# A change to a kernel

A Trainium2 kernel in Tile for eight cores. Each change is traced through the code before it is run; then its result is given, and at the end why.

## The inputs

From the reference program:

~~~python
kernel_name = 'mk_rec_standalone_d1_rec_9885f0'
~~~

The reference program's inputs, by name, type and shape, before any split over the cores:

~~~text
r_inputs: bfloat16 [4096, 201, 64]
L0_rec_att_bn_gamma: bfloat16 [192]
L0_rec_att_bn_beta: bfloat16 [192]
L0_rec_att_bn_mean: bfloat16 [192]
L0_rec_att_bn_var: bfloat16 [192]
L0_rec_att_W1: bfloat16 [192, 128]
L0_rec_att_b1: bfloat16 [128]
L0_rec_att_W2: bfloat16 [128, 64]
L0_rec_att_b2: bfloat16 [64]
L0_rec_att_W3: bfloat16 [64, 1]
L0_rec_att_b3: bfloat16 [1]
L0_rec_din_bn_gamma: bfloat16 [128]
L0_rec_din_bn_beta: bfloat16 [128]
L0_rec_din_bn_mean: bfloat16 [128]
L0_rec_din_bn_var: bfloat16 [128]
L0_rec_din_W1: bfloat16 [128, 200]
L0_rec_din_b1: bfloat16 [200]
L0_rec_din_W2: bfloat16 [200, 80]
L0_rec_din_b2: bfloat16 [80]
L0_rec_f_W: bfloat16 [80, 1]
L0_rec_f_b: bfloat16 [1]
~~~

## The kernel

This version passes the check below.

~~~python
import concourse.tile as tile
from concourse import bass, mybir
from concourse import dve_ops
BF = mybir.dt.bfloat16
F32 = mybir.dt.float32
ALU = mybir.AluOpType
ACTF = mybir.ActivationFunctionType
NB = 512
BLK = 32
NBLK = NB // BLK
SL = 50
IB = 25
NI = NBLK * IB
CH = 4
NCH = NI // CH
EPS = 0.001
SLOPE = 0.0003
def input_shard_spec():
    return {"r_inputs": (("core_a", "core_b", "hbm"), None, None)}
def kernel(tc, ins, outs):
    nc = tc.nc
    x = ins["r_inputs"]
    P = {k[len("L0_rec_"):]: v for k, v in ins.items() if k != "r_inputs"}
    out = outs[0]
    PE = mybir.EngineType.PE
    from contextlib import ExitStack
    with ExitStack() as es:
        es.enter_context(nc.allow_non_contiguous_dma(reason="small parameter vectors"))
        es.enter_context(nc.allow_low_precision(reason="bf16 activations"))
        cst = es.enter_context(tc.sbuf_pool(name="cst", bufs=1))
        xnp = es.enter_context(tc.sbuf_pool(name="xn", bufs=NBLK))
        xtp = es.enter_context(tc.sbuf_pool(name="xt", bufs=6))
        h1p = es.enter_context(tc.sbuf_pool(name="h1", bufs=4))
        h2p = es.enter_context(tc.sbuf_pool(name="h2", bufs=6))
        aip = es.enter_context(tc.sbuf_pool(name="ai", bufs=2))
        map_ = es.enter_context(tc.sbuf_pool(name="ma", bufs=2))
        pl1 = es.enter_context(tc.psum_pool(name="pl1", bufs=2))
        pl2 = es.enter_context(tc.psum_pool(name="pl2", bufs=2))
        pz = es.enter_context(tc.psum_pool(name="pz", bufs=1))
        pw = es.enter_context(tc.psum_pool(name="pw", bufs=1))
        news = cst.tile([128, 4, 64], BF, name="news")
        nc.scalar.dma_start(out=news[:], in_=x[:, 200, :].rearrange("(n p) d -> p n d", p=128))
        w1 = cst.tile([64, 3, 128], BF, name="w1")
        nc.scalar.dma_start(out=w1[:], in_=P["att_W1"].rearrange("(c p) h -> p c h", p=64))
        av = cst.tile([64, 4, 3], BF, name="av")
        for q, n in enumerate(("gamma", "beta", "mean", "var")):
            eng = nc.scalar if q % 2 else nc.gpsimd
            eng.dma_start(out=av[:, q, :], in_=P["att_bn_" + n].rearrange("(c p) -> p c", p=64))
        b1 = cst.tile([128, 1], BF, name="b1")
        nc.gpsimd.dma_start(out=b1[:], in_=P["att_b1"].rearrange("(p o) -> p o", o=1))
        w2 = cst.tile([128, 64], BF, name="w2")
        nc.scalar.dma_start(out=w2[:], in_=P["att_W2"][:, :])
        b2 = cst.tile([128, 1], BF, name="b2")
        w3 = cst.tile([128, 2], BF, name="w3")
        nc.vector.memset(w3[:], 0.0)
        for r in range(2):
            nc.gpsimd.dma_start(out=b2[r * 64:(r + 1) * 64, :], in_=P["att_b2"].rearrange("(p o) -> p o", o=1))
            nc.gpsimd.dma_start(out=w3[r * 64:(r + 1) * 64, r:r + 1], in_=P["att_W3"][:, :])
        b3 = cst.tile([128, 1], BF, name="b3")
        nc.gpsimd.dma_start(out=b3[:], in_=P["att_b3"].rearrange("(o q) -> o q", o=1).to_broadcast([128, 1]))
        xn, xt = [None] * NBLK, [None] * NBLK
        def load(k):
            t = xnp.tile([128, SL * 64], BF, name="xn")
            nc.sync.dma_start(
                out=t[:], in_=x[k * BLK:(k + 1) * BLK, 0:200, :].rearrange("b (j s) d -> b j (s d)", j=4))
            xn[k] = t
        def flip(k):
            t = xtp.tile([128, IB, 128], BF, name="xt")
            nc.sync.dma_start_transpose(out=t[:], in_=xn[k][:])
            xt[k] = t
        load(0)
        load(1)
        ident = cst.tile([128, 128], BF, name="ident")
        nc.gpsimd.memset(ident[:], 1.0)
        nc.gpsimd.affine_select(out=ident[:], in_=ident[:], compare_op=ALU.is_equal, fill=0.0, base=0,
                                pattern=[[-1, 128]], channel_multiplier=1)
        mask = cst.tile([128, BLK], BF, name="mask")
        nc.gpsimd.memset(mask[:], 1.0)
        nc.gpsimd.affine_select(out=mask[:], in_=mask[:], compare_op=ALU.is_ge, fill=0.0, base=0,
                                pattern=[[-4, BLK]], channel_multiplier=1)
        nc.gpsimd.affine_select(out=mask[:], in_=mask[:], compare_op=ALU.is_ge, fill=0.0, base=3,
                                pattern=[[4, BLK]], channel_multiplier=-1)
        i32 = cst.tile([128, 32], F32, name="i32")
        nc.vector.tensor_reduce(out=i32[:], in_=ident[:].rearrange("p (q b) -> p b q", q=4), op=ALU.add,
                                axis=mybir.AxisListType.X)
        ind = cst.tile([128, CH, 32, 4], BF, name="ind")
        for i in range(CH):
            nc.vector.tensor_copy(out=ind[:, i, :, :], in_=i32[:].unsqueeze(2).to_broadcast([128, 32, 4]))
        half = cst.tile([128, 3], F32, name="half")
        nc.gpsimd.memset(half[:], -0.5)
        ve = cst.tile([64, 3], F32, name="ve")
        nc.gpsimd.tensor_scalar(out=ve[:], in0=av[:, 3, :], scalar1=EPS, scalar2=1.0, op0=ALU.add, op1=ALU.mult)
        sc = cst.tile([64, 3], F32, name="sc")
        nc.gpsimd.tensor_tensor(out=sc[:], in0=ve[:], in1=half[0:64, :], op=ALU.pow)
        nc.vector.tensor_mul(out=sc[:], in0=sc[:], in1=av[:, 0, :])
        sh = cst.tile([64, 3], F32, name="sh")
        nc.vector.tensor_mul(out=sh[:], in0=sc[:], in1=av[:, 2, :])
        nc.vector.tensor_sub(out=sh[:], in0=av[:, 1, :], in1=sh[:])
        w1f = cst.tile([64, 3, 128], F32, name="w1f")
        nc.vector.tensor_copy(out=w1f[:], in_=w1[:])
        ws_ = cst.tile([64, 3, 128], F32, name="ws_")
        for c in range(3):
            nc.vector.tensor_scalar(out=ws_[:, c, :], in0=w1f[:, c, :], scalar1=sc[:, c:c + 1], scalar2=None, op0=ALU.mult)
        aw = cst.tile([128, 128], BF, name="aw")
        bw = cst.tile([64, 128], BF, name="bw")
        nc.vector.tensor_sub(out=aw[0:64, :], in0=ws_[:, 0, :], in1=ws_[:, 1, :])
        nc.vector.tensor_add(out=bw[:], in0=ws_[:, 1, :], in1=ws_[:, 2, :])
        nc.gpsimd.dma_start(out=aw[64:128, :], in_=aw[0:64, :])
        b2f = cst.tile([128, 1], F32, name="b2f")
        nc.vector.tensor_copy(out=b2f[:], in_=b2[:])
        b3f = cst.tile([128, 1], F32, name="b3f")
        nc.vector.tensor_copy(out=b3f[:], in_=b3[:])
        newst = cst.tile([64, NB], BF, name="newst")
        pn = pl2.tile([64, NB], BF, name="p2")
        for n in range(4):
            nc.tensor.transpose(pn[:, n * 128:(n + 1) * 128], news[:, n, :], ident[:])
        nc.vector.tensor_copy(out=newst[:], in_=pn[:])
        pc0 = pz.tile([128, 1], F32, name="z")
        for c in range(3):
            nc.tensor.matmul(pc0[:], w1f[:, c, :], sh[:, c:c + 1], start=c == 0, stop=c == 2)
        const = cst.tile([128, 1], F32, name="const")
        nc.vector.tensor_add(out=const[:], in0=pc0[:], in1=b1[:])
        pc = pl2.tile([128, NB], F32, name="p2")
        nc.tensor.matmul(pc[:], bw[:], newst[:], start=True, stop=True)
        cc = cst.tile([128, NB], F32, name="cc")
        nc.vector.tensor_scalar(out=cc[:], in0=pc[:], scalar1=const[:, 0:1], scalar2=None, op0=ALU.add)
        ccx = cst.tile([128, NBLK, BLK, 4], F32, name="ccx")
        for k in range(NBLK):
            (nc.vector if k < 2 else nc.gpsimd).tensor_copy(
                out=ccx[:, k, :, :], in_=cc[:, k * BLK:(k + 1) * BLK].unsqueeze(2).to_broadcast([128, BLK, 4]))
        chl = cst.tile([128, NBLK, 4, BLK], BF, name="chl")
        ccv = cc[:].rearrange("h (k b) -> h k b", b=BLK)
        for r in range(2):
            nc.vector.tensor_copy(out=chl[:, :, 2 * r, :], in_=ccv)
            nc.vector.tensor_sub(out=chl[:, :, 2 * r + 1, :], in0=ccv, in1=chl[:, :, 2 * r, :])
        ce = cst.tile([128, NBLK, 128], BF, name="ce")
        for g in range(2):
            pe_ = pl1.tile([128, 8, 128], BF, name="p1")
            for k in range(8):
                nc.tensor.transpose(pe_[:, k, :], chl[:, g * 8 + k, :, :].rearrange("h a b -> h (a b)"), ident[:])
            nc.vector.tensor_copy(out=ce[:, g * 8:(g + 1) * 8, :], in_=pe_[:])
        flip(0)
        for k in range(2, NBLK):
            load(k)
            flip(k - 1)
        flip(NBLK - 1)
        dv = cst.tile([64, 4, 2], BF, name="dv")
        for q, n in enumerate(("gamma", "beta", "mean", "var")):
            nc.gpsimd.dma_start(out=dv[:, q, :], in_=P["din_bn_" + n].rearrange("(c p) -> p c", p=64))
        d1 = cst.tile([64, 2, 200], BF, name="d1")
        nc.gpsimd.dma_start(out=d1[:], in_=P["din_W1"].rearrange("(c p) h -> p c h", p=64))
        db1 = cst.tile([100, 2], BF, name="db1")
        nc.gpsimd.dma_start(out=db1[:], in_=P["din_b1"].rearrange("(c p) -> p c", p=100))
        d2 = cst.tile([100, 2, 80], BF, name="d2")
        nc.gpsimd.dma_start(out=d2[:], in_=P["din_W2"].rearrange("(c p) h -> p c h", p=100))
        db2 = cst.tile([80, 1], BF, name="db2")
        nc.gpsimd.dma_start(out=db2[:], in_=P["din_b2"].rearrange("(p o) -> p o", o=1))
        fw = cst.tile([80, 1], BF, name="fw")
        nc.gpsimd.dma_start(out=fw[:], in_=P["f_W"][:, :])
        fb = cst.tile([1, 1], BF, name="fb")
        nc.gpsimd.dma_start(out=fb[:], in_=P["f_b"].rearrange("(p o) -> p o", o=1))
        dve_ = cst.tile([64, 2], F32, name="dve_")
        nc.gpsimd.tensor_scalar(out=dve_[:], in0=dv[:, 3, :], scalar1=EPS, scalar2=1.0, op0=ALU.add, op1=ALU.mult)
        dsc = cst.tile([64, 2], F32, name="dsc")
        nc.gpsimd.tensor_tensor(out=dsc[:], in0=dve_[:], in1=half[0:64, 0:2], op=ALU.pow)
        nc.gpsimd.tensor_mul(out=dsc[:], in0=dsc[:], in1=dv[:, 0, :])
        dsh = cst.tile([64, 2], F32, name="dsh")
        nc.gpsimd.tensor_mul(out=dsh[:], in0=dsc[:], in1=dv[:, 2, :])
        nc.gpsimd.tensor_sub(out=dsh[:], in0=dv[:, 1, :], in1=dsh[:])
        d1f = cst.tile([64, 2, 200], F32, name="d1f")
        nc.gpsimd.tensor_copy(out=d1f[:], in_=d1[:])
        du = cst.tile([128, 200], BF, name="du")
        dn = cst.tile([64, 200], BF, name="dn")
        nc.gpsimd.tensor_scalar(out=du[0:64, :], in0=d1[:, 0, :], scalar1=dsc[:, 0:1], scalar2=1.0, op0=ALU.mult, op1=ALU.mult)
        nc.gpsimd.tensor_scalar(out=dn[:], in0=d1[:, 1, :], scalar1=dsc[:, 1:2], scalar2=1.0, op0=ALU.mult, op1=ALU.mult)
        nc.gpsimd.dma_start(out=du[64:128, :], in_=du[0:64, :])
        ust = cst.tile([128, NB], BF, name="ust")
        h1s, h2s = {}, {}
        zt, mas, wst = {}, {}, {}
        def segs(c):
            i = c * CH
            while i < (c + 1) * CH:
                k = i // IB
                e = min((c + 1) * CH, (k + 1) * IB)
                yield k, i - k * IB, e - i, i - c * CH
                i = e
        def l1(c):
            p = pl1.tile([128, 2, CH * 128], F32, name="p1")
            onact = c % 3 == 2
            for k, i0, n, o in segs(c):
                for r in range(2):
                    rs = slice(r * 64, (r + 1) * 64)
                    dst = p[:, r, o * 128:(o + n) * 128]
                    nc.tensor.matmul(dst, aw[rs, :], xt[k][rs, i0:i0 + n, :], start=True, stop=not onact)
                if onact:
                    for r in range(2):
                        rs = slice(r * 64, (r + 1) * 64)
                        dst = p[:, r, o * 128:(o + n) * 128]
                        nc.tensor.matmul(dst, ce[rs, k, :], ind[rs, 0:n, :, :], start=False, stop=True)
            h = h1p.tile([128, 2, CH * 128], BF, name="h1")
            if onact:
                nc.scalar.activation(out=h[:], in_=p[:], func=ACTF.Relu)
            else:
                for k, i0, n, o in segs(c):
                    sl = slice(o * 128, (o + n) * 128)
                    ss = list(segs(c))
                    rr = [slice(0, 2)] if len(ss) == 1 else [slice(0, 1), slice(1, 2)]
                    for r in rr:
                        m = (r.stop - r.start) * n
                        nc.vector.custom_op(
                            dve_ops.TENSOR_ADD_SAT,
                            out=h[:, r, sl].rearrange("p r (i q) -> p (r i) q", q=128),
                            in0=p[:, r, sl].rearrange("p r (i q) -> p (r i) q", q=128),
                            in1=ccx[:, k, :, :].rearrange("h b j -> h (b j)").unsqueeze(1).to_broadcast([128, m, 128]),
                            s0=3.4028234663852886e38, s1=0.0)
            h1s[c] = h
        def l2(c):
            p = pl2.tile([128, CH * 128], F32, name="p2")
            for r in range(2):
                nc.tensor.matmul(p[r * 64:(r + 1) * 64, :], w2[:], h1s[c][:, r, :], start=True, stop=True)
            h = h2p.tile([128, CH * 128], BF, name="h2")
            nc.scalar.activation(out=h[:], in_=p[:], func=ACTF.Relu, bias=b2f[:, 0:1])
            h2s[c] = h
        def l3(gi):
            k, i = divmod(gi, IB)
            c, o = divmod(gi, CH)
            if i == 0:
                zt[k] = pz.tile([128, SL], F32, name="z")
            nc.tensor.matmul(zt[k][:, 2 * i:2 * i + 2], h2s[c][:, o * 128:(o + 1) * 128], w3[:], start=True, stop=True)
            if i == IB - 1:
                a = aip.tile([128, SL], F32, name="ai")
                nc.scalar.activation(out=a[:], in_=zt[k][:], func=ACTF.Sigmoid, bias=b3f[:, 0:1])
                m = map_.tile([128, SL, BLK], BF, name="ma")
                nc.gpsimd.tensor_tensor(out=m[:], in0=mask[:].unsqueeze(1).to_broadcast([128, SL, BLK]),
                                        in1=a[:].unsqueeze(2).to_broadcast([128, SL, BLK]), op=ALU.mult)
                mas[k] = m
        def wsum(k, i):
            if i == 0:
                wst[k] = pw.tile([128, 2, BLK], F32, name="w")
            w = wst[k]
            nc.tensor.matmul(w[:], xn[k][:, i * 128:(i + 1) * 128], mas[k][:, 2 * i:2 * i + 2, :],
                             start=i == 0, stop=i == IB - 1)
            if i == IB - 1:
                for r in range(2):
                    rs = slice(r * 64, (r + 1) * 64)
                    nc.vector.tensor_copy(out=ust[rs, k * BLK:(k + 1) * BLK], in_=w[rs, r, :])
        G = 2
        zp = wp = 0
        ready = {}
        rnd = 0
        with tc.manual_schedule(engines={PE, mybir.EngineType.Activation, mybir.EngineType.DVE}):
            while wp < NI:
                g = rnd * G
                for c in range(g, g + G):
                    if c < NCH:
                        l1(c)
                for c in range(g - G, g):
                    if 0 <= c < NCH:
                        l2(c)
                n = 0
                while zp < NI and zp // CH < g - G and n < 12:
                    l3(zp)
                    zp += 1
                    n += 1
                    if zp % IB == 0:
                        ready[zp // IB - 1] = rnd
                        break
                n = 0
                while wp < NI and ready.get(wp // IB, rnd) + 2 < rnd and n < 12:
                    wsum(*divmod(wp, IB))
                    wp += 1
                    n += 1
                    if wp % IB == 0:
                        break
                rnd += 1
        pb = pz.tile([100, 2], F32, name="z")
        for m in range(2):
            for c in range(2):
                nc.tensor.matmul(pb[:, m:m + 1], d1f[:, c, m * 100:(m + 1) * 100], dsh[:, c:c + 1], start=c == 0, stop=c == 1)
        bd1 = cst.tile([100, 2], F32, name="bd1")
        nc.vector.tensor_add(out=bd1[:], in0=pb[:], in1=db1[:])
        bd2 = cst.tile([80, 1], F32, name="bd2")
        nc.vector.tensor_copy(out=bd2[:], in_=db2[:])
        fbf = cst.tile([1, 1], F32, name="fbf")
        nc.vector.tensor_copy(out=fbf[:], in_=fb[:])
        a1 = cst.tile([100, 2, NB], BF, name="a1")
        t1 = cst.tile([100, 2, NB], F32, name="t1")
        for m in range(2):
            pd = pl2.tile([100, NB], F32, name="p2")
            ms = slice(m * 100, (m + 1) * 100)
            nc.tensor.matmul(pd[:], du[:, ms], ust[:], start=True, stop=False)
            nc.tensor.matmul(pd[:], dn[:, ms], newst[:], start=False, stop=True)
            nc.scalar.activation(out=t1[:, m, :], in_=pd[:], func=ACTF.Identity, bias=bd1[:, m:m + 1])
            nc.vector.scalar_tensor_tensor(out=a1[:, m, :], in0=t1[:, m, :], scalar=SLOPE, in1=t1[:, m, :],
                                           op0=ALU.mult, op1=ALU.max)
        pd2 = pw.tile([80, NB], F32, name="w")
        for m in range(2):
            nc.tensor.matmul(pd2[:], d2[:, m, :], a1[:, m, :], start=m == 0, stop=m == 1)
        t2 = cst.tile([80, NB], F32, name="t2")
        nc.scalar.activation(out=t2[:], in_=pd2[:], func=ACTF.Identity, bias=bd2[:, 0:1])
        a2 = cst.tile([80, NB], BF, name="a2")
        nc.vector.scalar_tensor_tensor(out=a2[:], in0=t2[:], scalar=SLOPE, in1=t2[:], op0=ALU.mult, op1=ALU.max)
        pd3 = pz.tile([1, NB], F32, name="z")
        nc.tensor.matmul(pd3[:], fw[:], a2[:], start=True, stop=True)
        y = cst.tile([1, NB], BF, name="y")
        nc.scalar.activation(out=y[:], in_=pd3[:], func=ACTF.Sigmoid, bias=fbf[:, 0:1])
        every = cst.tile([1, 8, NB], BF, name="every")
        with tc.collective(replica_groups=[list(range(8))], shared_outs=[every[:]], sems=1) as co:
            (recv,) = co.sems
            inc = co.remote_dma_broadcast_einops(every[:], y[:], remote_sem=recv, repeat="R p f -> S p R f")
            co.wait_inc(recv, inc, acquire=[every[:]])
        nc.sync.dma_start(out=out[:, :].rearrange("(p f) o -> p (f o)", p=1), in_=every[:].rearrange("p r f -> p (r f)"))
~~~

## The check

Each version is built for the chip and then run in the instruction-level simulator with its race detector on. The run must end, and the outputs must be finite and agree with the reference within bounds. A version can fail by a data race, a semaphore race, a deadlock, NaN or inf, wrong values, a read of memory that it has not written, or a refusal by the build. The simulator fills memory that was never written with NaN and refuses most reads of bytes that still belong to an earlier tile. Tile gives a tile its slot at its first write; tiles of one tag take their slots in the order in which the code first writes them, while other ready work may be reordered; a deadlock over slots is found when the kernel is built.

## Change 1, to the kernel above

~~~diff
--- before.py
+++ after.py
@@ -1,3 +1,4 @@
+from contextlib import ExitStack
 import concourse.tile as tile
 from concourse import bass, mybir
 from concourse import dve_ops
@@ -5,6 +6,7 @@
 F32 = mybir.dt.float32
 ALU = mybir.AluOpType
 ACTF = mybir.ActivationFunctionType
+ENG = mybir.EngineType
 NB = 512
 BLK = 32
 NBLK = NB // BLK
@@ -13,137 +15,164 @@
 NI = NBLK * IB
 CH = 4
 NCH = NI // CH
+G = 2
 EPS = 0.001
 SLOPE = 0.0003
+BIG = 3.4028234663852886e38
 def input_shard_spec():
     return {"r_inputs": (("core_a", "core_b", "hbm"), None, None)}
+def col(v):
+    return v.rearrange("(p o) -> p o", o=1)
 def kernel(tc, ins, outs):
     nc = tc.nc
     x = ins["r_inputs"]
     P = {k[len("L0_rec_"):]: v for k, v in ins.items() if k != "r_inputs"}
     out = outs[0]
-    PE = mybir.EngineType.PE
-    from contextlib import ExitStack
     with ExitStack() as es:
         es.enter_context(nc.allow_non_contiguous_dma(reason="small parameter vectors"))
         es.enter_context(nc.allow_low_precision(reason="bf16 activations"))
         cst = es.enter_context(tc.sbuf_pool(name="cst", bufs=1))
         xnp = es.enter_context(tc.sbuf_pool(name="xn", bufs=NBLK))
-        xtp = es.enter_context(tc.sbuf_pool(name="xt", bufs=6))
-        h1p = es.enter_context(tc.sbuf_pool(name="h1", bufs=4))
-        h2p = es.enter_context(tc.sbuf_pool(name="h2", bufs=6))
+        xtp = es.enter_context(tc.sbuf_pool(name="xt", bufs=5))
+        h1p = es.enter_context(tc.sbuf_pool(name="h1", bufs=5))
+        h2p = es.enter_context(tc.sbuf_pool(name="h2", bufs=4))
         aip = es.enter_context(tc.sbuf_pool(name="ai", bufs=2))
-        map_ = es.enter_context(tc.sbuf_pool(name="ma", bufs=2))
-        pl1 = es.enter_context(tc.psum_pool(name="pl1", bufs=2))
-        pl2 = es.enter_context(tc.psum_pool(name="pl2", bufs=2))
-        pz = es.enter_context(tc.psum_pool(name="pz", bufs=1))
-        pw = es.enter_context(tc.psum_pool(name="pw", bufs=1))
+        map_ = es.enter_context(tc.sbuf_pool(name="ma", bufs=3))
+        psp = es.enter_context(tc.psum_pool(name="psp", bufs=1))
+        p1 = psp.tile([128, 4, 512], F32, name="p1")
+        p2 = psp.tile([128, 2, 512], F32, name="p2")
+        zw = psp.tile([128, 2, 512], F32, name="zw")
+        xn, xt = [None] * NBLK, [None] * NBLK
+        def xsrc(k):
+            return x[k * BLK:(k + 1) * BLK, 0:200, :].rearrange("b (j s) d -> b j (s d)", j=4)
+        xn[0] = xnp.tile([128, SL * 64], BF, name="xn")
+        cuts = [0, 8, 16, 25]
+        for a, b in zip(cuts, cuts[1:]):
+            nc.sync.dma_start(out=xn[0][:, a * 128:b * 128], in_=xsrc(0)[:, :, a * 128:b * 128])
+        def load(k):
+            xn[k] = xnp.tile([128, SL * 64], BF, name="xn")
+            nc.sync.dma_start(out=xn[k][:], in_=xsrc(k))
+        def flip(k):
+            xt[k] = xtp.tile([128, IB, 128], BF, name="xt")
+            nc.sync.dma_start_transpose(out=xt[k][:], in_=xn[k][:])
+        vr = cst.tile([4, 192], BF, name="vr")
+        w1 = cst.tile([128, 3, 128], BF, name="w1")
         news = cst.tile([128, 4, 64], BF, name="news")
+        nc.scalar.dma_start(out=vr[3:4, :], in_=P["att_bn_var"].rearrange("(o p) -> o p", o=1))
+        nc.gpsimd.dma_start(out=vr[0:1, :], in_=P["att_bn_gamma"].rearrange("(o p) -> o p", o=1))
+        nc.scalar.dma_start(out=w1[0:64], in_=P["att_W1"].rearrange("(c p) h -> p c h", p=64))
+        nc.gpsimd.dma_start(out=vr[1:2, :], in_=P["att_bn_beta"].rearrange("(o p) -> o p", o=1))
+        nc.scalar.dma_start(out=w1[64:128], in_=P["att_W1"].rearrange("(c p) h -> p c h", p=64))
+        nc.gpsimd.dma_start(out=vr[2:3, :], in_=P["att_bn_mean"].rearrange("(o p) -> o p", o=1))
         nc.scalar.dma_start(out=news[:], in_=x[:, 200, :].rearrange("(n p) d -> p n d", p=128))
-        w1 = cst.tile([64, 3, 128], BF, name="w1")
-        nc.scalar.dma_start(out=w1[:], in_=P["att_W1"].rearrange("(c p) h -> p c h", p=64))
-        av = cst.tile([64, 4, 3], BF, name="av")
-        for q, n in enumerate(("gamma", "beta", "mean", "var")):
-            eng = nc.scalar if q % 2 else nc.gpsimd
-            eng.dma_start(out=av[:, q, :], in_=P["att_bn_" + n].rearrange("(c p) -> p c", p=64))
+        nc.scalar.preload_act_table_set("sigmoid_and_others")
+        load(1)
+        load(2)
         b1 = cst.tile([128, 1], BF, name="b1")
-        nc.gpsimd.dma_start(out=b1[:], in_=P["att_b1"].rearrange("(p o) -> p o", o=1))
+        nc.scalar.dma_start(out=b1[:], in_=col(P["att_b1"]))
         w2 = cst.tile([128, 64], BF, name="w2")
         nc.scalar.dma_start(out=w2[:], in_=P["att_W2"][:, :])
         b2 = cst.tile([128, 1], BF, name="b2")
-        w3 = cst.tile([128, 2], BF, name="w3")
-        nc.vector.memset(w3[:], 0.0)
+        w3 = cst.tile([128, 1], BF, name="w3")
         for r in range(2):
-            nc.gpsimd.dma_start(out=b2[r * 64:(r + 1) * 64, :], in_=P["att_b2"].rearrange("(p o) -> p o", o=1))
-            nc.gpsimd.dma_start(out=w3[r * 64:(r + 1) * 64, r:r + 1], in_=P["att_W3"][:, :])
+            nc.scalar.dma_start(out=b2[r * 64:(r + 1) * 64, :], in_=col(P["att_b2"]))
+            nc.scalar.dma_start(out=w3[r * 64:(r + 1) * 64, :], in_=P["att_W3"][:, :])
         b3 = cst.tile([128, 1], BF, name="b3")
-        nc.gpsimd.dma_start(out=b3[:], in_=P["att_b3"].rearrange("(o q) -> o q", o=1).to_broadcast([128, 1]))
-        xn, xt = [None] * NBLK, [None] * NBLK
-        def load(k):
-            t = xnp.tile([128, SL * 64], BF, name="xn")
-            nc.sync.dma_start(
-                out=t[:], in_=x[k * BLK:(k + 1) * BLK, 0:200, :].rearrange("b (j s) d -> b j (s d)", j=4))
-            xn[k] = t
-        def flip(k):
-            t = xtp.tile([128, IB, 128], BF, name="xt")
-            nc.sync.dma_start_transpose(out=t[:], in_=xn[k][:])
-            xt[k] = t
-        load(0)
-        load(1)
+        nc.scalar.dma_start(out=b3[:], in_=P["att_b3"].rearrange("(o q) -> o q", o=1).to_broadcast([128, 1]))
+        flip(1)
+        for k in range(3, NBLK):
+            load(k)
+            flip(k - 1)
+        flip(NBLK - 1)
         ident = cst.tile([128, 128], BF, name="ident")
-        nc.gpsimd.memset(ident[:], 1.0)
+        nc.vector.memset(ident[:], 1.0)
         nc.gpsimd.affine_select(out=ident[:], in_=ident[:], compare_op=ALU.is_equal, fill=0.0, base=0,
                                 pattern=[[-1, 128]], channel_multiplier=1)
-        mask = cst.tile([128, BLK], BF, name="mask")
-        nc.gpsimd.memset(mask[:], 1.0)
-        nc.gpsimd.affine_select(out=mask[:], in_=mask[:], compare_op=ALU.is_ge, fill=0.0, base=0,
-                                pattern=[[-4, BLK]], channel_multiplier=1)
-        nc.gpsimd.affine_select(out=mask[:], in_=mask[:], compare_op=ALU.is_ge, fill=0.0, base=3,
-                                pattern=[[4, BLK]], channel_multiplier=-1)
+        half = cst.tile([128, 3], F32, name="half")
+        nc.vector.memset(half[:], -0.5)
+        mask = cst.tile([128, 16], BF, name="mask")
+        nc.vector.memset(mask[:], 1.0)
+        xt[0] = xtp.tile([128, IB, 128], BF, name="xt")
+        for q, (a, b) in enumerate(zip(cuts, cuts[1:])):
+            for (c0, c1, bank, eng) in ((a, min(b, a + 8), q, q % 2), (a + 8, b, 3, 1)):
+                if c1 <= c0:
+                    continue
+                pt = p1[:, bank, :].bitcast(BF).rearrange("p (i q) -> p i q", q=128)
+                for i in range(c0, c1):
+                    nc.tensor.transpose(pt[:, i - c0, :], xn[0][:, i * 128:(i + 1) * 128], ident[:])
+                if eng:
+                    nc.scalar.copy(out=xt[0][:, c0:c1, :], in_=pt[:, 0:c1 - c0, :])
+                else:
+                    nc.vector.tensor_copy(out=xt[0][:, c0:c1, :], in_=pt[:, 0:c1 - c0, :])
+        pv = zw[:, 0, 0:64].bitcast(BF)
+        for c in range(3):
+            for r in range(2):
+                nc.tensor.transpose(pv[r * 64:(r + 1) * 64, 4 * c:4 * c + 4], vr[:, c * 64:(c + 1) * 64],
+                                    ident[0:4, 0:4])
+        av = cst.tile([128, 3, 4], F32, name="av")
+        nc.vector.tensor_copy(out=av[:], in_=pv[:, 0:12].rearrange("p (c q) -> p c q", q=4))
+        ve = cst.tile([128, 3], F32, name="ve")
+        nc.vector.tensor_scalar(out=ve[:], in0=av[:, :, 3], scalar1=EPS, scalar2=None, op0=ALU.add)
+        sc = cst.tile([128, 3], F32, name="sc")
+        nc.gpsimd.tensor_tensor(out=sc[:], in0=ve[:], in1=half[:], op=ALU.pow)
+        nc.vector.tensor_mul(out=sc[:], in0=sc[:], in1=av[:, :, 0])
+        tb = cst.tile([128, 128], F32, name="tb")
+        nc.vector.tensor_scalar(out=tb[:], in0=w1[:, 1, :], scalar1=sc[:, 1:2], scalar2=None, op0=ALU.mult)
+        aw = cst.tile([128, 128], BF, name="aw")
+        nc.vector.scalar_tensor_tensor(out=aw[:], in0=w1[:, 0, :], scalar=sc[:, 0:1], in1=tb[:], op0=ALU.mult, op1=ALU.subtract)
+        bw = cst.tile([64, 128], BF, name="bw")
+        nc.vector.scalar_tensor_tensor(out=bw[:], in0=w1[0:64, 2, :], scalar=sc[0:64, 2:3], in1=tb[0:64, :], op0=ALU.mult, op1=ALU.add)
+        sh = cst.tile([128, 3], F32, name="sh")
+        nc.vector.tensor_mul(out=sh[:], in0=sc[:], in1=av[:, :, 2])
+        nc.vector.tensor_sub(out=sh[:], in0=av[:, :, 1], in1=sh[:])
+        w1f = cst.tile([64, 3, 128], F32, name="w1f")
+        nc.gpsimd.tensor_copy(out=w1f[:], in_=w1[0:64])
+        newst = cst.tile([64, NB], BF, name="newst")
+        pn = p2[0:64, 0, 0:256].bitcast(BF)
+        for n in range(4):
+            nc.tensor.transpose(pn[:, n * 128:(n + 1) * 128], news[:, n, :], ident[:])
+        nc.vector.tensor_copy(out=newst[:], in_=pn)
+        pc0 = zw[:, 1, 0:1]
+        for c in range(3):
+            nc.tensor.matmul(pc0, w1f[:, c, :], sh[0:64, c:c + 1], start=c == 0, stop=c == 2)
+        const = cst.tile([128, 1], F32, name="const")
+        nc.vector.tensor_add(out=const[:], in0=pc0, in1=b1[:])
+        pc = p2[:, 1, :]
+        nc.tensor.matmul(pc, bw[:], newst[:], start=True, stop=True)
+        ccx = cst.tile([128, NBLK, BLK, 4], F32, name="ccx")
+        pcv = pc.rearrange("h (k b) -> h k b", b=BLK)
+        nc.vector.tensor_scalar(out=ccx[:, 0], in0=pcv[:, 0, :].unsqueeze(2).to_broadcast([128, BLK, 4]),
+                                scalar1=const[:, 0:1], scalar2=None, op0=ALU.add)
+        nc.scalar.activation(out=ccx[:, 1:].rearrange("h k b j -> h (k b) j"),
+                             in_=pc[:, BLK:].unsqueeze(2).to_broadcast([128, NB - BLK, 4]),
+                             func=ACTF.Identity, bias=const[:, 0:1])
+        chl = cst.tile([128, NBLK, 4, BLK], BF, name="chl")
+        ce = cst.tile([128, NBLK, 128], BF, name="ce")
+        for q, (a, b) in enumerate(((0, 1), (1, 8), (8, 16))):
+            v = nc.vector if q == 0 else nc.gpsimd
+            for r in range(2):
+                v.tensor_copy(out=chl[:, a:b, 2 * r, :], in_=ccx[:, a:b, :, 0])
+                v.tensor_sub(out=chl[:, a:b, 2 * r + 1, :], in0=ccx[:, a:b, :, 0], in1=chl[:, a:b, 2 * r, :])
+            pe_ = zw[:, q % 2, :].bitcast(BF).rearrange("p (k h) -> p k h", h=128)
+            for k in range(a, b):
+                nc.tensor.transpose(pe_[:, k - a, :], chl[:, k].rearrange("h a b -> h (a b)"), ident[:])
+            (nc.vector.tensor_copy if q == 0 else nc.scalar.copy)(out=ce[:, a:b, :], in_=pe_[:, 0:b - a, :])
         i32 = cst.tile([128, 32], F32, name="i32")
         nc.vector.tensor_reduce(out=i32[:], in_=ident[:].rearrange("p (q b) -> p b q", q=4), op=ALU.add,
                                 axis=mybir.AxisListType.X)
         ind = cst.tile([128, CH, 32, 4], BF, name="ind")
         for i in range(CH):
-            nc.vector.tensor_copy(out=ind[:, i, :, :], in_=i32[:].unsqueeze(2).to_broadcast([128, 32, 4]))
-        half = cst.tile([128, 3], F32, name="half")
-        nc.gpsimd.memset(half[:], -0.5)
-        ve = cst.tile([64, 3], F32, name="ve")
-        nc.gpsimd.tensor_scalar(out=ve[:], in0=av[:, 3, :], scalar1=EPS, scalar2=1.0, op0=ALU.add, op1=ALU.mult)
-        sc = cst.tile([64, 3], F32, name="sc")
-        nc.gpsimd.tensor_tensor(out=sc[:], in0=ve[:], in1=half[0:64, :], op=ALU.pow)
-        nc.vector.tensor_mul(out=sc[:], in0=sc[:], in1=av[:, 0, :])
-        sh = cst.tile([64, 3], F32, name="sh")
-        nc.vector.tensor_mul(out=sh[:], in0=sc[:], in1=av[:, 2, :])
-        nc.vector.tensor_sub(out=sh[:], in0=av[:, 1, :], in1=sh[:])
-        w1f = cst.tile([64, 3, 128], F32, name="w1f")
-        nc.vector.tensor_copy(out=w1f[:], in_=w1[:])
-        ws_ = cst.tile([64, 3, 128], F32, name="ws_")
-        for c in range(3):
-            nc.vector.tensor_scalar(out=ws_[:, c, :], in0=w1f[:, c, :], scalar1=sc[:, c:c + 1], scalar2=None, op0=ALU.mult)
-        aw = cst.tile([128, 128], BF, name="aw")
-        bw = cst.tile([64, 128], BF, name="bw")
-        nc.vector.tensor_sub(out=aw[0:64, :], in0=ws_[:, 0, :], in1=ws_[:, 1, :])
-        nc.vector.tensor_add(out=bw[:], in0=ws_[:, 1, :], in1=ws_[:, 2, :])
-        nc.gpsimd.dma_start(out=aw[64:128, :], in_=aw[0:64, :])
+            nc.gpsimd.tensor_copy(out=ind[:, i, :, :], in_=i32[:].unsqueeze(2).to_broadcast([128, 32, 4]))
+        for r in range(2):
+            m = mask[r * 64:(r + 1) * 64, :]
+            nc.gpsimd.affine_select(out=m, in_=m, compare_op=ALU.is_ge, fill=0.0, base=0,
+                                    pattern=[[-4, 16]], channel_multiplier=1)
+            nc.gpsimd.affine_select(out=m, in_=m, compare_op=ALU.is_ge, fill=0.0, base=3,
+                                    pattern=[[4, 16]], channel_multiplier=-1)
         b2f = cst.tile([128, 1], F32, name="b2f")
-        nc.vector.tensor_copy(out=b2f[:], in_=b2[:])
+        nc.gpsimd.tensor_copy(out=b2f[:], in_=b2[:])
         b3f = cst.tile([128, 1], F32, name="b3f")
-        nc.vector.tensor_copy(out=b3f[:], in_=b3[:])
-        newst = cst.tile([64, NB], BF, name="newst")
-        pn = pl2.tile([64, NB], BF, name="p2")
-        for n in range(4):
-            nc.tensor.transpose(pn[:, n * 128:(n + 1) * 128], news[:, n, :], ident[:])
-        nc.vector.tensor_copy(out=newst[:], in_=pn[:])
-        pc0 = pz.tile([128, 1], F32, name="z")
-        for c in range(3):
-            nc.tensor.matmul(pc0[:], w1f[:, c, :], sh[:, c:c + 1], start=c == 0, stop=c == 2)
-        const = cst.tile([128, 1], F32, name="const")
-        nc.vector.tensor_add(out=const[:], in0=pc0[:], in1=b1[:])
-        pc = pl2.tile([128, NB], F32, name="p2")
-        nc.tensor.matmul(pc[:], bw[:], newst[:], start=True, stop=True)
-        cc = cst.tile([128, NB], F32, name="cc")
-        nc.vector.tensor_scalar(out=cc[:], in0=pc[:], scalar1=const[:, 0:1], scalar2=None, op0=ALU.add)
-        ccx = cst.tile([128, NBLK, BLK, 4], F32, name="ccx")
-        for k in range(NBLK):
-            (nc.vector if k < 2 else nc.gpsimd).tensor_copy(
-                out=ccx[:, k, :, :], in_=cc[:, k * BLK:(k + 1) * BLK].unsqueeze(2).to_broadcast([128, BLK, 4]))
-        chl = cst.tile([128, NBLK, 4, BLK], BF, name="chl")
-        ccv = cc[:].rearrange("h (k b) -> h k b", b=BLK)
-        for r in range(2):
-            nc.vector.tensor_copy(out=chl[:, :, 2 * r, :], in_=ccv)
-            nc.vector.tensor_sub(out=chl[:, :, 2 * r + 1, :], in0=ccv, in1=chl[:, :, 2 * r, :])
-        ce = cst.tile([128, NBLK, 128], BF, name="ce")
-        for g in range(2):
-            pe_ = pl1.tile([128, 8, 128], BF, name="p1")
-            for k in range(8):
-                nc.tensor.transpose(pe_[:, k, :], chl[:, g * 8 + k, :, :].rearrange("h a b -> h (a b)"), ident[:])
-            nc.vector.tensor_copy(out=ce[:, g * 8:(g + 1) * 8, :], in_=pe_[:])
-        flip(0)
-        for k in range(2, NBLK):
-            load(k)
-            flip(k - 1)
-        flip(NBLK - 1)
+        nc.gpsimd.tensor_copy(out=b3f[:], in_=b3[:])
         dv = cst.tile([64, 4, 2], BF, name="dv")
         for q, n in enumerate(("gamma", "beta", "mean", "var")):
             nc.gpsimd.dma_start(out=dv[:, q, :], in_=P["din_bn_" + n].rearrange("(c p) -> p c", p=64))
@@ -154,15 +183,15 @@
         d2 = cst.tile([100, 2, 80], BF, name="d2")
         nc.gpsimd.dma_start(out=d2[:], in_=P["din_W2"].rearrange("(c p) h -> p c h", p=100))
         db2 = cst.tile([80, 1], BF, name="db2")
-        nc.gpsimd.dma_start(out=db2[:], in_=P["din_b2"].rearrange("(p o) -> p o", o=1))
+        nc.gpsimd.dma_start(out=db2[:], in_=col(P["din_b2"]))
         fw = cst.tile([80, 1], BF, name="fw")
         nc.gpsimd.dma_start(out=fw[:], in_=P["f_W"][:, :])
         fb = cst.tile([1, 1], BF, name="fb")
-        nc.gpsimd.dma_start(out=fb[:], in_=P["f_b"].rearrange("(p o) -> p o", o=1))
-        dve_ = cst.tile([64, 2], F32, name="dve_")
-        nc.gpsimd.tensor_scalar(out=dve_[:], in0=dv[:, 3, :], scalar1=EPS, scalar2=1.0, op0=ALU.add, op1=ALU.mult)
+        nc.gpsimd.dma_start(out=fb[:], in_=col(P["f_b"]))
+        dvv = cst.tile([64, 2], F32, name="dvv")
+        nc.gpsimd.tensor_scalar(out=dvv[:], in0=dv[:, 3, :], scalar1=EPS, scalar2=1.0, op0=ALU.add, op1=ALU.mult)
         dsc = cst.tile([64, 2], F32, name="dsc")
-        nc.gpsimd.tensor_tensor(out=dsc[:], in0=dve_[:], in1=half[0:64, 0:2], op=ALU.pow)
+        nc.gpsimd.tensor_tensor(out=dsc[:], in0=dvv[:], in1=half[0:64, 0:2], op=ALU.pow)
         nc.gpsimd.tensor_mul(out=dsc[:], in0=dsc[:], in1=dv[:, 0, :])
         dsh = cst.tile([64, 2], F32, name="dsh")
         nc.gpsimd.tensor_mul(out=dsh[:], in0=dsc[:], in1=dv[:, 2, :])
@@ -174,9 +203,13 @@
         nc.gpsimd.tensor_scalar(out=du[0:64, :], in0=d1[:, 0, :], scalar1=dsc[:, 0:1], scalar2=1.0, op0=ALU.mult, op1=ALU.mult)
         nc.gpsimd.tensor_scalar(out=dn[:], in0=d1[:, 1, :], scalar1=dsc[:, 1:2], scalar2=1.0, op0=ALU.mult, op1=ALU.mult)
         nc.gpsimd.dma_start(out=du[64:128, :], in_=du[0:64, :])
+        bd2 = cst.tile([80, 1], F32, name="bd2")
+        nc.gpsimd.tensor_copy(out=bd2[:], in_=db2[:])
+        fbf = cst.tile([1, 1], F32, name="fbf")
+        nc.gpsimd.tensor_copy(out=fbf[:], in_=fb[:])
+        bd1 = cst.tile([100, 2], F32, name="bd1")
         ust = cst.tile([128, NB], BF, name="ust")
-        h1s, h2s = {}, {}
-        zt, mas, wst = {}, {}, {}
+        h1s, h2s, mas = {}, {}, {}
         def segs(c):
             i = c * CH
             while i < (c + 1) * CH:
@@ -185,125 +218,134 @@
                 yield k, i - k * IB, e - i, i - c * CH
                 i = e
         def l1(c):
-            p = pl1.tile([128, 2, CH * 128], F32, name="p1")
-            onact = c % 3 == 2
-            for k, i0, n, o in segs(c):
+            ss = list(segs(c))
+            act = {0: 1, 1: 0, 2: None}[c % 3]
+            pb = [p1[:, (c % 2) * 2 + r, :] for r in range(2)]
+            for k, i0, n, o in ss:
                 for r in range(2):
                     rs = slice(r * 64, (r + 1) * 64)
-                    dst = p[:, r, o * 128:(o + n) * 128]
-                    nc.tensor.matmul(dst, aw[rs, :], xt[k][rs, i0:i0 + n, :], start=True, stop=not onact)
-                if onact:
-                    for r in range(2):
-                        rs = slice(r * 64, (r + 1) * 64)
-                        dst = p[:, r, o * 128:(o + n) * 128]
-                        nc.tensor.matmul(dst, ce[rs, k, :], ind[rs, 0:n, :, :], start=False, stop=True)
+                    nc.tensor.matmul(pb[r][:, o * 128:(o + n) * 128], aw[rs, :], xt[k][rs, i0:i0 + n, :],
+                                     start=True, stop=act != r)
+                if act is not None:
+                    rs = slice(act * 64, (act + 1) * 64)
+                    nc.tensor.matmul(pb[act][:, o * 128:(o + n) * 128], ce[rs, k, :], ind[rs, 0:n, :, :],
+                                     start=False, stop=True)
             h = h1p.tile([128, 2, CH * 128], BF, name="h1")
-            if onact:
-                nc.scalar.activation(out=h[:], in_=p[:], func=ACTF.Relu)
-            else:
-                for k, i0, n, o in segs(c):
-                    sl = slice(o * 128, (o + n) * 128)
-                    ss = list(segs(c))
-                    rr = [slice(0, 2)] if len(ss) == 1 else [slice(0, 1), slice(1, 2)]
-                    for r in rr:
-                        m = (r.stop - r.start) * n
-                        nc.vector.custom_op(
-                            dve_ops.TENSOR_ADD_SAT,
-                            out=h[:, r, sl].rearrange("p r (i q) -> p (r i) q", q=128),
-                            in0=p[:, r, sl].rearrange("p r (i q) -> p (r i) q", q=128),
-                            in1=ccx[:, k, :, :].rearrange("h b j -> h (b j)").unsqueeze(1).to_broadcast([128, m, 128]),
-                            s0=3.4028234663852886e38, s1=0.0)
             h1s[c] = h
-        def l2(c):
-            p = pl2.tile([128, CH * 128], F32, name="p2")
-            for r in range(2):
-                nc.tensor.matmul(p[r * 64:(r + 1) * 64, :], w2[:], h1s[c][:, r, :], start=True, stop=True)
-            h = h2p.tile([128, CH * 128], BF, name="h2")
-            nc.scalar.activation(out=h[:], in_=p[:], func=ACTF.Relu, bias=b2f[:, 0:1])
-            h2s[c] = h
+            def addrelu(o_ap, i_ap, k, n):
+                nc.vector.custom_op(
+                    dve_ops.TENSOR_ADD_SAT,
+                    out=o_ap.rearrange("p (i q) -> p i q", q=128), in0=i_ap.rearrange("p (i q) -> p i q", q=128),
+                    in1=ccx[:, k].rearrange("h b j -> h (b j)").unsqueeze(1).to_broadcast([128, n, 128]),
+                    s0=BIG, s1=0.0)
+            if act is None and len(ss) == 1:
+                b0 = (c % 2) * 2
+                addrelu(h[:].rearrange("p r f -> p (r f)"), p1[:, b0:b0 + 2, :].rearrange("p r f -> p (r f)"),
+                        ss[0][0], 2 * CH)
+                return
+            for r in range(2):
+                if act == r:
+                    nc.scalar.activation(out=h[:, r, :], in_=pb[r], func=ACTF.Relu)
+                else:
+                    for k, i0, n, o in ss:
+                        sl = slice(o * 128, (o + n) * 128)
+                        addrelu(h[:, r, sl], pb[r][:, sl], k, n)
+        def l2(cs):
+            for q, c in enumerate(cs):
+                for r in range(2):
+                    nc.tensor.matmul(p2[r * 64:(r + 1) * 64, q, :], w2[:], h1s[c][:, r, :], start=True, stop=True)
+            h = h2p.tile([128, G, CH * 128], BF, name="h2")
+            nc.scalar.activation(out=h[:, 0:len(cs), :], in_=p2[:, 0:len(cs), :], func=ACTF.Relu, bias=b2f[:, 0:1])
+            for q, c in enumerate(cs):
+                h2s[c] = h[:, q, :]
         def l3(gi):
             k, i = divmod(gi, IB)
             c, o = divmod(gi, CH)
-            if i == 0:
-                zt[k] = pz.tile([128, SL], F32, name="z")
-            nc.tensor.matmul(zt[k][:, 2 * i:2 * i + 2], h2s[c][:, o * 128:(o + 1) * 128], w3[:], start=True, stop=True)
+            for r in range(2):
+                rs = slice(r * 64, (r + 1) * 64)
+                nc.tensor.matmul(zw[:, r, i:i + 1], h2s[c][rs, o * 128:(o + 1) * 128], w3[rs, :],
+                                 start=i == 0, stop=True, skip_group_check=True)
             if i == IB - 1:
-                a = aip.tile([128, SL], F32, name="ai")
-                nc.scalar.activation(out=a[:], in_=zt[k][:], func=ACTF.Sigmoid, bias=b3f[:, 0:1])
-                m = map_.tile([128, SL, BLK], BF, name="ma")
-                nc.gpsimd.tensor_tensor(out=m[:], in0=mask[:].unsqueeze(1).to_broadcast([128, SL, BLK]),
-                                        in1=a[:].unsqueeze(2).to_broadcast([128, SL, BLK]), op=ALU.mult)
+                a = aip.tile([128, IB, 2], F32, name="ai")
+                nc.scalar.activation(out=a[:].rearrange("p i r -> p r i"), in_=zw[:, :, 0:IB], func=ACTF.Sigmoid,
+                                     bias=b3f[:, 0:1])
+                m = map_.tile([128, SL, 16], BF, name="ma")
+                v = nc.vector if k == NBLK - 1 else nc.gpsimd
+                v.tensor_tensor(out=m[:], in0=mask[:].unsqueeze(1).to_broadcast([128, SL, 16]),
+                                in1=a[:].rearrange("p i r -> p (i r)").unsqueeze(2).to_broadcast([128, SL, 16]),
+                                op=ALU.mult)
                 mas[k] = m
         def wsum(k, i):
-            if i == 0:
-                wst[k] = pw.tile([128, 2, BLK], F32, name="w")
-            w = wst[k]
-            nc.tensor.matmul(w[:], xn[k][:, i * 128:(i + 1) * 128], mas[k][:, 2 * i:2 * i + 2, :],
-                             start=i == 0, stop=i == IB - 1)
+            for r in range(2):
+                rs = slice(r * 64, (r + 1) * 64)
+                nc.tensor.matmul(zw[:, r, 64:96], xn[k][rs, i * 128:(i + 1) * 128],
+                                 mas[k][rs, 2 * i:2 * i + 2, :],
+                                 start=i == 0 and k == NBLK - 1, stop=i == IB - 1, skip_group_check=True)
             if i == IB - 1:
                 for r in range(2):
                     rs = slice(r * 64, (r + 1) * 64)
-                    nc.vector.tensor_copy(out=ust[rs, k * BLK:(k + 1) * BLK], in_=w[rs, r, :])
-        G = 2
+                    nc.vector.tensor_copy(
+                        out=ust[rs, k * BLK:(k + 1) * BLK].rearrange("d (r b) -> d r b", r=2),
+                        in_=zw[rs, :, 64 + 16 * r:80 + 16 * r])
+        a1 = cst.tile([100, 2, NB], BF, name="a1")
+        a2 = cst.tile([80, NB], BF, name="a2")
+        y = cst.tile([1, NB], BF, name="y")
+        def din_bias():
+            for m in range(2):
+                for c in range(2):
+                    nc.tensor.matmul(p1[0:100, 3, m:m + 1], d1f[:, c, m * 100:(m + 1) * 100], dsh[:, c:c + 1],
+                                     start=c == 0, stop=c == 1)
+            nc.vector.tensor_add(out=bd1[:], in0=p1[0:100, 3, 0:2], in1=db1[:])
+        def din(lo, hi):
+            s, n = slice(lo, hi), hi - lo
+            for m in range(2):
+                ms = slice(m * 100, (m + 1) * 100)
+                pd = p1[0:100, m, 0:n]
+                nc.tensor.matmul(pd, dn[:, ms], newst[:, s], start=True, stop=False)
+                nc.tensor.matmul(pd, du[:, ms], ust[:, s], start=False, stop=True)
+                nc.scalar.activation(out=a1[:, m, s], in_=pd, func=ACTF.Prelu, bias=bd1[:, m:m + 1], alpha=SLOPE)
+            for m in range(2):
+                nc.tensor.matmul(p1[0:80, 2, 0:n], d2[:, m, :], a1[:, m, s], start=m == 0, stop=m == 1)
+            nc.scalar.activation(out=a2[:, s], in_=p1[0:80, 2, 0:n], func=ACTF.Prelu, bias=bd2[:, 0:1], alpha=SLOPE)
+            nc.tensor.matmul(p1[0:1, 3, 0:n], fw[:], a2[:, s], start=True, stop=True)
+            nc.scalar.activation(out=y[:, s], in_=p1[0:1, 3, 0:n], func=ACTF.Sigmoid, bias=fbf[:, 0:1])
         zp = wp = 0
         ready = {}
         rnd = 0
-        with tc.manual_schedule(engines={PE, mybir.EngineType.Activation, mybir.EngineType.DVE}):
+        biased = False
+        with tc.manual_schedule(engines={ENG.PE, ENG.Activation, ENG.DVE}):
             while wp < NI:
                 g = rnd * G
-                for c in range(g, g + G):
-                    if c < NCH:
-                        l1(c)
-                for c in range(g - G, g):
-                    if 0 <= c < NCH:
-                        l2(c)
+                for c in range(g, min(g + G, NCH)):
+                    l1(c)
+                cs = [c for c in range(g - G, g) if 0 <= c < NCH]
+                if cs:
+                    l2(cs)
+                if g >= NCH and not biased:
+                    din_bias()
+                    biased = True
+                n = 0
+                while wp < NI and ready.get(wp // IB, rnd) + 1 < rnd and n < 12:
+                    wsum(*divmod(wp, IB))
+                    wp += 1
+                    n += 1
+                    if wp % IB == 0:
+                        if wp == NI - IB:
+                            assert biased
+                            din(0, NB - BLK)
+                        break
                 n = 0
                 while zp < NI and zp // CH < g - G and n < 12:
+                    if zp % IB == 0 and wp < (zp // IB - 1) * IB:
+                        break
                     l3(zp)
                     zp += 1
                     n += 1
                     if zp % IB == 0:
                         ready[zp // IB - 1] = rnd
                         break
-                n = 0
-                while wp < NI and ready.get(wp // IB, rnd) + 2 < rnd and n < 12:
-                    wsum(*divmod(wp, IB))
-                    wp += 1
-                    n += 1
-                    if wp % IB == 0:
-                        break
                 rnd += 1
-        pb = pz.tile([100, 2], F32, name="z")
-        for m in range(2):
-            for c in range(2):
-                nc.tensor.matmul(pb[:, m:m + 1], d1f[:, c, m * 100:(m + 1) * 100], dsh[:, c:c + 1], start=c == 0, stop=c == 1)
-        bd1 = cst.tile([100, 2], F32, name="bd1")
-        nc.vector.tensor_add(out=bd1[:], in0=pb[:], in1=db1[:])
-        bd2 = cst.tile([80, 1], F32, name="bd2")
-        nc.vector.tensor_copy(out=bd2[:], in_=db2[:])
-        fbf = cst.tile([1, 1], F32, name="fbf")
-        nc.vector.tensor_copy(out=fbf[:], in_=fb[:])
-        a1 = cst.tile([100, 2, NB], BF, name="a1")
-        t1 = cst.tile([100, 2, NB], F32, name="t1")
-        for m in range(2):
-            pd = pl2.tile([100, NB], F32, name="p2")
-            ms = slice(m * 100, (m + 1) * 100)
-            nc.tensor.matmul(pd[:], du[:, ms], ust[:], start=True, stop=False)
-            nc.tensor.matmul(pd[:], dn[:, ms], newst[:], start=False, stop=True)
-            nc.scalar.activation(out=t1[:, m, :], in_=pd[:], func=ACTF.Identity, bias=bd1[:, m:m + 1])
-            nc.vector.scalar_tensor_tensor(out=a1[:, m, :], in0=t1[:, m, :], scalar=SLOPE, in1=t1[:, m, :],
-                                           op0=ALU.mult, op1=ALU.max)
-        pd2 = pw.tile([80, NB], F32, name="w")
-        for m in range(2):
-            nc.tensor.matmul(pd2[:], d2[:, m, :], a1[:, m, :], start=m == 0, stop=m == 1)
-        t2 = cst.tile([80, NB], F32, name="t2")
-        nc.scalar.activation(out=t2[:], in_=pd2[:], func=ACTF.Identity, bias=bd2[:, 0:1])
-        a2 = cst.tile([80, NB], BF, name="a2")
-        nc.vector.scalar_tensor_tensor(out=a2[:], in0=t2[:], scalar=SLOPE, in1=t2[:], op0=ALU.mult, op1=ALU.max)
-        pd3 = pz.tile([1, NB], F32, name="z")
-        nc.tensor.matmul(pd3[:], fw[:], a2[:], start=True, stop=True)
-        y = cst.tile([1, NB], BF, name="y")
-        nc.scalar.activation(out=y[:], in_=pd3[:], func=ACTF.Sigmoid, bias=fbf[:, 0:1])
+            din(NB - BLK, NB)
         every = cst.tile([1, 8, NB], BF, name="every")
         with tc.collective(replica_groups=[list(range(8))], shared_outs=[every[:]], sems=1) as co:
             (recv,) = co.sems
~~~

### Trace

1. The diff, hunk by hunk.
   - Header: names `ENG`, `G`, `BIG` and `col`.
   - Pools: `xt` goes 6→5, `h1` 4→5, `h2` 6→4 and `ma` 2→3. Four PSUM pools become the fixed tiles `p1` (4 banks), `p2` (2) and `zw` (2).
   - Loads: `xn[0]` arrives in three pieces. Batch-norm rows go to `vr`, and `w1` is doubled over 128 partitions. `flip(1)` and the loop up to `flip(NBLK - 1)` move up.
   - Setup: `xt[0]` is built by PE transposes through `p1`. `av`, `aw`, `bw`, `ccx`, `chl`, `ce` and the half masks are recomputed.
   - Main: `l1` takes one half on ACT, `l2` works on a pair of chunks, `l3` writes `zw[:, r, 0:25]`, and `wsum` writes `zw[:, r, 64:96]`.
   - Tail: `din_bias` and `din` use `p1`, partly inside the loop.

2. PSUM space: 4+2+2 = 8 banks of 2 KiB, which is exactly what exists. Each tile is fp32 with 512 columns per bank, and the bf16 views stay inside a bank (8 transposes × 128 × 2 B = 2 KiB). This fits.

3. `xt[0]` transposes, with cuts 0, 8, 16, 25. Pieces 0–8 and 8–16 use banks 0 and 1. The piece 16–25 splits into 16–24 in bank 2 and 24–25 in bank 3. For the first two pieces `c1 <= c0` skips the second tuple. All 25 blocks are written, from an `xn[0]` whose three DMAs cover columns 0–3200.

4. Parameters. `vr` rows 0–3 are each filled by a DMA, and the six transposes place [64,4] at columns 4c of both partition halves, so `av[:, c, q]` is complete. `aw` = w1[0]·sc0 − w1[1]·sc1 and `bw` = w1[2]·sc2 + w1[1]·sc1 match the old formulas. `w3` is now [128,1] with both halves loaded, so dropping its memset leaves no unwritten bytes.

5. Do the shared `zw` banks break accumulation? `l3` has `start=i == 0`, and `wsum` starts only for k = 15. The Trainium skill's PSUM page says a first matmul clears the written-bits of the whole bank in the quadrants it writes, leaving the data. `wsum(k)` with no start therefore needs `l3(k+1, 0)` before it, and `l3(k+2, 0)` only after it ends. Running the rounds:
   - R5: `zp`=25, ready[0]=5.
   - R6: `zp`=37, so `l3(1,0)` has run.
   - R7: `wsum(0)` starts. R9: `wp`=25, and only then does `l3` of block 2 start.
   - R30: `wp`=200 and `zp`=225, which is R5 shifted by 25 rounds.
   - R51: `zp`=400. R52: `wp`=375 and `din(0, 480)`. R53: `wsum(15, 0)` with start. R55: `wp`=400.

   The guard `wp < (zp // IB - 1) * IB` holds the second condition. Block 15 starts its own groups in both banks. The sums are sound.

6. Do row tiles meet in one bank? In `l1`, `l3` and `wsum`, half r always goes to a bank reserved for r, so the two halves write different banks. This closes it for these three.

7. `wsum` geometry: the rows of half r hold 16 batches × 4. The output is two positions × 64 dims by two positions × 16 batches. The copy takes `zw[rs, :, 64 + 16 * r:80 + 16 * r]`, the diagonal, with the bank as batch half. That fills all 32 batch columns of `ust`.

8. `h2` slots: four pair tiles. Round R+1's activation needs the pair from four earlier to be finished, so `zp` ≥ 8(R−3) after round R. From step 5, R5 gives 25 ≥ 16, R8 gives 50 ≥ 40 and R11 gives 75 ≥ 64. `zp` trails the available 8(R−1) by at most 7, below the allowed 16. `h1` holds at most 4 live tiles in 5 slots. Neither blocks.

9. `ma` and `ai`: at most two or three blocks overlap; `wsum` frees the `ma` tiles in order, and the mask multiply that follows the sigmoid frees the `ai` tiles. `din_bias` at R50 reuses `p1` bank 3 after chunk 99 is evacuated, an access on the same tile that Tile orders. `assert biased` holds at R52.

10. `xt` slots: `xtp` has `bufs=5`, and every tile carries `name="xt"`, so all share one tag. In which order are they first written? In code order:
    - `flip(1)`, then `for k in range(3, NBLK): load(k); flip(k - 1)`, which gives `flip(2)` to `flip(14)`;
    - then `flip(NBLK - 1)`, which is `flip(15)`;
    - only afterwards `xt[0] = xtp.tile(...)` and its first write by the copies from `pt`.

    `xt[0]` is the sixteenth tile of the tag. The old code ran `flip(0)` first.

11. Can `flip(6)` get a slot? `flip(1)` to `flip(5)` take all five. `flip(6)` needs `xt[1]` released, which follows its last reader. `xt[1]` is read by `l1(6)` (i = 24..27, with i = 25 in block 1) through `l1(12)`. PE is in `tc.manual_schedule`, so those matmuls follow `l1(0)`, whose operand is `xt[0][rs, 0:4, :]`.

12. Can `xt[0]` be written early? Its transposes need only `xn[0]`, `ident` and `p1`, but the copies into `xt[0]` need a slot of the tag. First writes within a tag follow code order, so these copies come after the first write of `xt[15]`. That waits on `flip(6)`, which waits on `l1(12)`, behind `l1(0)`, which waits on `xt[0]`. The cycle is closed on every schedule. Even a free choice between queues does not help, since the order is fixed inside the tag and sixteen tiles share five slots.

13. Remaining places. The half-mask `affine_select` on partitions 64–127 relies on the channel count beginning at the slice; the Trainium skill does not say. `Prelu` with `alpha` is a ScalarE function. Neither is reached before the slot cycle.

14. Weighing: PSUM bits, `h2` slots and geometry hold up. The `xt` cycle is certain and is met while the build schedules, before any data moves. The mask is only a possible doubt and comes later. The forecast is a deadlock over the `xt` slots.

Verdict before the run: it deadlocks (chance of passing: 5 in 100).

### Result

The version deadlocked.

~~~text
concourse.bass_interp.DeadlockException: Deadlock detected!
Tile xt_172 (needed by I-173, InstDmaTransposeAnt from kernel.py::57) is waiting for a slot of tag 'xt' (without tag= or offset=, a tile's tag is its name) of pool 'xt' (bufs=5); all of that tag's slots are held by xt_152, xt_156, xt_160, xt_164, xt_168.
If the tiles on a line above must be live at the same time, raise bufs= for their tag or give some of them another tag.
Core 0, ins I-177, InstDmaTransposeAnt from kernel.py::57 deadlocked waiting for instruction I-173, InstDmaTransposeAnt from kernel.py::57 to start in instruction I-177
Core 0, ins I-181, InstDmaTransposeAnt from kernel.py::57 deadlocked waiting for instruction I-177, InstDmaTransposeAnt from kernel.py::57 to start in instruction I-181
Core 0, ins I-224, InstTensorCopy from kernels/tile_
~~~

## Trying a fix

Steps 10 to 12 found it: `xt_172` is the tile of `flip(6)`, `xt_152` to `xt_168` are those of `flip(1)` to `flip(5)`, and I-177 and I-181 queue behind I-173. Block 0's copies must precede the flips; moving only its `tile()` call gives no slot.

~~~diff
--- before.py
+++ after.py
@@ -80,9 +80,4 @@
         b3 = cst.tile([128, 1], BF, name="b3")
         nc.scalar.dma_start(out=b3[:], in_=P["att_b3"].rearrange("(o q) -> o q", o=1).to_broadcast([128, 1]))
-        flip(1)
-        for k in range(3, NBLK):
-            load(k)
-            flip(k - 1)
-        flip(NBLK - 1)
         ident = cst.tile([128, 128], BF, name="ident")
         nc.vector.memset(ident[:], 1.0)
@@ -105,4 +100,9 @@
                 else:
                     nc.vector.tensor_copy(out=xt[0][:, c0:c1, :], in_=pt[:, 0:c1 - c0, :])
+        flip(1)
+        for k in range(3, NBLK):
+            load(k)
+            flip(k - 1)
+        flip(NBLK - 1)
         pv = zw[:, 0, 0:64].bitcast(BF)
         for c in range(3):
~~~

`xt[0]` now takes the first slot and `flip(1)` to `flip(4)` the other four. `flip(5)` waits for `l1(6)`, the last reader of block 0, which needs only blocks 0 and 1. No tile is added, so space is unchanged. What the deadlock may have hidden remains: the shifted `affine_select`, `Prelu`, and the written-bits shared in `zw`. Their recounts hold, so a pass is likelier than not. Chance of passing: 80 in 100.

The patched version stopped with an error in the simulator.

~~~text
concourse.bass_interp.WorkerFailure: Worker process crashed during simulation: 1 (exit code 1), 2 (exit code 1), 3 (exit code 1), 4 (exit code 1), 5 (exit code 1), 6 (exit code 1), 7 (exit code 1), 8 (exit code 1)
Worker 1 raised NotImplementedError: the simulator doesn't model ACTIVATE function Prelu
(The other workers' errors are in this exception's `raised`, and on stderr.)
~~~

### A second try, on top of the first

The slot cycle is gone: worker 1 now raises `NotImplementedError` for "ACTIVATE function Prelu", a second fault that the deadlock hid. Workers 1 to 8 exited with code 1; the other workers' errors are not printed. Change 1 set it off: `din` replaced the earlier `Identity` activation and the `scalar_tensor_tensor` by `ACTF.Prelu` with `alpha=SLOPE`, at two places, `a1` (twice per call) and `a2` (once). No other printed line uses `Prelu`. The repair must give the same function by modelled instructions: max(SLOPE·t, t), which equals Prelu because SLOPE lies between 0 and 1. `Identity` with bias into fp32 `t1` and `t2`, then a DVE multiply and max, is the form that passed in the first kernel. Both calls of `din`, their column ranges and the banks of `p1` stay as changed.

~~~diff
--- before.py
+++ after.py
@@ -290,4 +290,6 @@
         a1 = cst.tile([100, 2, NB], BF, name="a1")
         a2 = cst.tile([80, NB], BF, name="a2")
+        t1 = cst.tile([100, 2, NB], F32, name="t1")
+        t2 = cst.tile([80, NB], F32, name="t2")
         y = cst.tile([1, NB], BF, name="y")
         def din_bias():
@@ -304,8 +306,12 @@
                 nc.tensor.matmul(pd, dn[:, ms], newst[:, s], start=True, stop=False)
                 nc.tensor.matmul(pd, du[:, ms], ust[:, s], start=False, stop=True)
-                nc.scalar.activation(out=a1[:, m, s], in_=pd, func=ACTF.Prelu, bias=bd1[:, m:m + 1], alpha=SLOPE)
+                nc.scalar.activation(out=t1[:, m, s], in_=pd, func=ACTF.Identity, bias=bd1[:, m:m + 1])
+                nc.vector.scalar_tensor_tensor(out=a1[:, m, s], in0=t1[:, m, s], scalar=SLOPE, in1=t1[:, m, s],
+                                               op0=ALU.mult, op1=ALU.max)
             for m in range(2):
                 nc.tensor.matmul(p1[0:80, 2, 0:n], d2[:, m, :], a1[:, m, s], start=m == 0, stop=m == 1)
-            nc.scalar.activation(out=a2[:, s], in_=p1[0:80, 2, 0:n], func=ACTF.Prelu, bias=bd2[:, 0:1], alpha=SLOPE)
+            nc.scalar.activation(out=t2[:, s], in_=p1[0:80, 2, 0:n], func=ACTF.Identity, bias=bd2[:, 0:1])
+            nc.vector.scalar_tensor_tensor(out=a2[:, s], in0=t2[:, s], scalar=SLOPE, in1=t2[:, s],
+                                           op0=ALU.mult, op1=ALU.max)
             nc.tensor.matmul(p1[0:1, 3, 0:n], fw[:], a2[:, s], start=True, stop=True)
             nc.scalar.activation(out=y[:, s], in_=p1[0:1, 3, 0:n], func=ACTF.Sigmoid, bias=fbf[:, 0:1])
~~~

No `Prelu` remains, and the replacement matches the first kernel's arithmetic. `t1` and `t2` add 4096 + 2048 bytes per partition to roughly 199,000, below the usable space of about 208 KiB. In the manual order each DVE step follows its activation and precedes the matmul that reads it, so no cycle arises. Wrong values or a race elsewhere could still show, since no run has yet reached the comparison. Chance of passing: 82 in 100.

The patched version passed the check.

The run confirms both cures together: the deadlock over tag `xt` and the unmodelled `Prelu` are gone, and the outputs agree in the simulator; the patched version was not run on a chip. The second patch adds no order beyond what its fault needs. The first is a little stricter than the rule asks, and its sentence that block 0's copies must precede the flips is too strong: with five slots, `flip(1)` to `flip(4)` could have stayed ahead of those copies, and only `flip(5)` and the later flips had to follow them. Given up are the early place in the code of the flips and of the loads from block 3 on and, in `din`, the single activation per result, for a DVE step and 6144 more bytes per partition. No other place needs mending.

## Why change 1 failed

What decides the case is the settled rule printed with the check: a tile gets its slot at its first write, and tiles of one tag are first written in code order. In the kernel before the change `flip(0)` stood before all other flips, so a flip that lacked a slot waited only on readers of older tiles.

The second fault has another rule: the check can judge only functions that its simulator models. The Trainium skill's page on the ScalarE tables names Prelu and its slope per side, so that refusal speaks of the checker and not of the engine. For a slope between 0 and 1, an `Identity` activation and then `ALU.mult` and `ALU.max` give the same function. The kernel before the change used that form, which kept it clear of the gap.

On a chip. The build stops while the instructions are being ordered, so no program exists and nothing reaches a chip.

The trace in hindsight. Steps 10, 11 and 12 decided the verdict, and they hold: `xt[0]` is the sixteenth tile of the tag, and `flip(6)` needs a slot that only `l1(12)` frees. I-224, `InstTensorCopy`, is likely a copy into `xt[0]`, since its line is cut.

Step 13 rightly put `Prelu` behind the slot cycle, but took it as harmless because ScalarE has it. Whether the simulator models it was a separate question, which no printed line answered before the first try ran.

Step 13's doubt on the half-mask `affine_select` is settled for the simulator: the patched version keeps those lines and passes. The same pass bears out the shared `zw` bits of step 5 and the geometry of step 7, for the simulator only, and, at the build, the `h2` slots of step 8.

To carry over. When one tile of a rotating tag gets a new producer placed after a loop that fills the same tag, list the tag's first writes in code order. Check that no tile needed by the first consumer stands behind `bufs` or more tiles that only later consumers release. A deadlock found at build time hides every fault that needs a run, so weigh each newly used function separately.
